# A change to a kernel

A Trainium2 kernel in raw Bass. Each change is traced through the code before it is run; then its result is given, and at the end why.

## The inputs

The reference program's inputs, by name, type and shape:

~~~text
x: float32 [12500, 64]
src: int32 [400000]
dst: int32 [400000]
edge_attr_32: float32 [400000, 32]
L0_gnn_u: float32 [16, 32]
L0_gnn_W1: float32 [192, 64]
L0_gnn_b1: float32 [64]
L0_gnn_W2: float32 [160, 64]
L0_gnn_b2: float32 [64]
L1_gnn_W1: float32 [64, 64]
L1_gnn_b1: float32 [64]
L1_gnn_We1: float32 [32, 64]
L1_gnn_be1: float32 [64]
L1_gnn_bias1: float32 [64]
L1_gnn_W2: float32 [64, 64]
L1_gnn_b2: float32 [64]
L1_gnn_We2: float32 [32, 64]
L1_gnn_be2: float32 [64]
L1_gnn_bias2: float32 [64]
L1_gnn_g1: float32 [64]
L1_gnn_beta1: float32 [64]
L1_gnn_g2: float32 [64]
L1_gnn_beta2: float32 [64]
~~~

## The kernel

This version passes the check below. Parts that the changes do not touch are left out, as marked.

~~~python
import concourse.bass as bass
from concourse import mybir
from contextlib import ExitStack
N, E, P, F, C, G = 12500, 400000, 128, 64, 32, 32
TILES = E // P
S = 5
STEPS = TILES // S
RING = 4
HEAD = 1 + RING
ITERS = (STEPS - HEAD) // RING
assert STEPS == HEAD + ITERS * RING
USES = [len(range(u, STEPS, RING)) for u in range(RING)]
NB = -(-N // P)
NPAD = NB * P
GB = 7
NG = NB // GB
# ... lines 17 to 33 stand in the diff
    ctx = ExitStack()
    with ctx:
        def sb(name, shape, dt=fp32):
            return ctx.enter_context(nc.sbuf_tensor(name, shape, dt))
        def ps(name, shape):
            return ctx.enter_context(nc.psum_tensor(name, shape, fp32))
        def sem(name):
            return ctx.enter_context(nc.semaphore(name))
        def dram(name, shape, dt=fp32):
# ... lines 43 to 58 stand in the diff
        wrap = sb("wrap", [P, P])
        ones = sb("ones", [P, P])
# ... lines 61 to 68 stand in the diff
        w_glob = [sb(f"w_glob{l}", [G + 1, F]) for l in range(2)]
# ... lines 70 to 76 left out
        first = sb("first", [P, NB + 1])
        last = sb("last", [P, NB])
        degree = sb("degree", [P, NB])
# ... lines 80 to 103 stand in the diff
        xflat = xn[:, :, :].rearrange("p b f -> p (b f)")
        tile_rows = xflat[:, 0:2 * GB * P].bitcast(i32).rearrange("p (h q e) -> p h q e", h=2, e=P)
        is_less = xflat[:, 2 * GB * P:3 * GB * P].rearrange("p (q e) -> p q e", e=P)
        xt = sb("xt", [F, 2, GB * P])
# ... lines 108 to 145 stand in the diff
        m14 = sb("m14", [P, 5, 2 * GB])
# ... lines 147 to 150 left out
        pre_ps = ps("pre_ps", [P, 2, 512])
        sum_ps = ps("sum_ps", [P, 4, 512])
        turn_ps = sum_ps[:, 2:4, :]
        out_ps = ps("out_ps", [P, 512])
        stat_ps = ps("stat_ps", [P, 512])
        turn = turn_ps.rearrange("p h n -> p (h n)")
        pre_wide = pre_ps[:, :, :].rearrange("p h n -> p (h n)")
# ... lines 158 to 160 left out
        xt_in = [sem(f"xt_in{h}") for h in range(2)]
# ... lines 162 to 174 stand in the diff
        act_step = sem("act_step")
# ... lines 176 to 181 left out
        first_known = sem("first_known")
# ... lines 183 to 222 stand in the diff
        cat_turned = [sem(f"cat_turned{l}") for l in range(3)]
# ... lines 224 to 249 left out
            def wait(self):
                self.engine.wait_ge(self.own, self.base + self.n)
            def link(self, ins):
                self.note(ins)
                self.wait()
        def loop(engine, times, body, count=None, per=None):
# ... lines 256 to 284 left out
            def loads(self, l, each=16):
                return (self.turn + l * USES[self.slot]) * each + each
            def pair_loads(self, l=0):
                return (self.turn + l * USES[self.pair]) * 16 + 16
        def pipeline(engine, body, lead=0, lag=0):
            for n in range(-lead, HEAD):
                body(Step(0, n))
            tail = -(-lead // RING) or 1
            with engine.Fori(1, ITERS + 1 - tail) as i:
                for j in range(1, RING + 1):
                    body(Step(i, j))
            for n in range(STEPS - tail * RING, STEPS + lag):
                body(Step(0, n))
        def wait(engine, on, value):
            if not isinstance(value, int) or value > 0:
                engine.wait_ge(on, value)
        def column(table, k):
            return table[:, bass.ds(k, 1)]
        def over(row, shape, axis):
            return row.unsqueeze(axis).to_broadcast(shape)
        block = ctx.enter_context(nc.Block())
        def wait_for_table(engine, l):
            if l == 0:
                engine.wait_ge(b_out[1], 16 * NG // 2)
            else:
                engine.wait_ge(table_out[l - 1], 16 * (NG, NG // 2)[l - 1])
# ... lines 311 to 320 stand in the diff
            sp.dma_start(tile_firsts[:, :], a["first_steps"].rearrange("(q c) -> q c", c=PER)).then_inc(firsts_in, 16)
            loads = [
# ... lines 323 to 354 left out
            sp.wait_ge(ab_kept, NG)
            store_b(sp, NG - 1)
            def load_index(m):
                sp.dma_start(index[:, m.slot:m.slot + m.both, :], a["src_steps"][bass.ds(m.number, m.both), :, :]
# ... lines 359 to 376 stand in the diff
            sp.wait_ge(pad_out, 16)
            for h in range(2):
                sp.wait_ge(b_out[h], 16 * NG // 2)
            for l in range(3):
                if l:
                    wait_for_table(sp, l)
                def steps(at, l=l):
                    m = at + 6
                    early = l == 0 and isinstance(m.number, int) and m.number < RING
                    if m.real and m.opens_pair and not early:
                        for u in range(2):
                            wait(sp, rows_in[l][m.slot + u], m.turn * (16 * S))
                        load_index(m)
                    m = at + 5
                    if l == 0 and m.real:
                        wait(sp, pre_done, m.number - RING + 1)
                        sp.reg_load(rank_regs, tile_ranks[:, bass.ds(m.number * S, S)])
                        for s in range(S):
# ... lines 395 to 400 stand in the diff
                        sp.dma_start(eat[:, m.slot:m.slot + m.both, :, :],
# ... lines 402 to 420 stand in the diff
                            if g >= 2:
# ... lines 422 to 424 left out
                        if g >= 2:
                            sp.wait_ge(x1_made, g - 1)
                            b0 = (g - 2) * GB
# ... lines 428 to 441 left out
            sp.dma_start(out[(NB - 1) * P:N, :], conv[0:REST, NB - 1, :]).then_inc(out_done, 16)
            sp.wait_ge(out_done, 16 * (NG // 2 + 1))
        @block.gpsimd
        def _(pool):
            for m in (tri, ident, before, shift, wrap, ones):
                nc.gpsimd.memset(m[:, :], 0.0 if m in (ident, shift, wrap) else 1.0).then_inc(pool_step, 1)
            nc.gpsimd.memset(unreal[:, :], -1.0).then_inc(pool_step, 1)
            exact = dict(allow_small_or_imprecise_dtypes=True)
# ... lines 450 to 460 stand in the diff
                                              (wrap, ALU.not_equal, 1.0, P - 1, 1, -1),
                                              (unreal, ALU.is_ge, 0.0, -REST, 1, 0)):
                nc.gpsimd.affine_select(out=m[:, :], in_=m[:, :], compare_op=op, fill=fill, base=base,
                                        pattern=[[st, P]], channel_multiplier=ch).then_inc(consts, 1)
            pool.wait_ge(tile_known, 1)
            dst_rows = a["dst_rows"]
            for g in range(NG):
                if g >= 2:
                    pool.wait_ge(rows_compared, g - 1)
                for q in range(GB):
                    b = g * GB + q
                    nc.gpsimd.indirect_dma_start(
                        tile_rows[:, g % 2, q, :], None, dst_rows[:, :],
                        bass.IndirectOffsetOnAxis(ap=tile_of[:, b:b + 1], axis=0)).then_inc(tile_rows_in[g % 2], 16)
            pool.wait_ge(place_known, 1)
            pool.wait_ge(ab_kept, NG)
            pool.wait_ge(term_low, NG)
            for b in range(NB):
# ... lines 479 to 489 stand in the diff
                def steps(at, l=l):
                    wait(pool, added if l == 0 else tile_summed[l],
                         (at.number - RING + 1) * (1 if l == 0 else S))
                    pool.wait_ge(index_in[at.pair], at.pair_loads(l))
                    pool.nop(nofuse=True)
                    for s in range(S):
                        to = message[:, at.slot, s, 0:F] if l == 1 else rows[:, at.slot, s, :]
                        nc.gpsimd.indirect_dma_start(
                            to, None, source_table[l][:, :],
# ... lines 499 to 514 stand in the diff
                        for q in range(GB):
                            nc.gpsimd.indirect_dma_start(
# ... lines 517 to 521 left out
        def _(pe):
# ... lines 523 to 545 left out
            pe.wait_ge(first_known, 1)
            mm(stat_ps[:, 0:NB], shift[:, :], first[:, 0:NB], start=True, stop=False)
            mm(stat_ps[:, 0:NB], wrap[:, :], first[:, 1:NB + 1], start=False, stop=True).then_inc(last_ps, 1)
# ... lines 549 to 628 stand in the diff
                        pe.wait_ge(cat_made[l], g + 1)
                        if not (peeled and h == 0):
                            pe.wait_ge(cat_t_made[l], g)
                        for q in range(GB):
                            one = nc.tensor.transpose(turn[0:CAT, q * P:(q + 1) * P], cat[:, h, q, :], ident[:, :])
                        one.then_inc(cat_turned[l], 1)
# ... lines 635 to 669 left out
        def _(act):
            copy = nc.scalar.copy
            for g in range(NG):
# ... lines 673 to 678 left out
                copy(terms_b[:, g * GB:(g + 1) * GB, 0:F], of[:, :, 0:F]).then_inc(term_high, 1)
                if g >= 2:
                    act.wait_ge(b_out[h], 16 * (g // 2))
                copy(b_rows[:, h, :, :], of[:, :, F:P]).then_inc(ab_kept, 1)
                act.wait_ge(term_rest, g + 1)
# ... lines 684 to 711 stand in the diff
                        act.wait_ge(cat_turned[l], g + 1)
                        if not peeled:
                            act.wait_ge(node_out[l], i * 2 + h - 1)
                        copy(cat_t[:, h, :], turn[0:CAT, 0:GB * P]).then_inc(cat_t_made[l], 1)
# ... lines 716 to 743 left out
        def _(dve):
# ... lines 745 to 747 left out
            def after_norm(src, centre, result, m, n, var_sem, dev_sem, done, g):
# ... lines 749 to 756 left out
                V.tensor_tensor(result, centre, over(m[:, 4, :], wide, 2), ALU.mult).then_inc(done, 1)
            def prefix():
# ... lines 759 to 761 left out
                link(V.tensor_tensor(t[3][:, :], t[3][:, :], stat_ps[:, 128:128 + NB], ALU.add))
            V.memset(w_edge[:, :], 0.0)
# ... lines 764 to 770 stand in the diff
            dve.wait_ge(consts, N_CONSTS)
            link(V.tensor_scalar(tf[0][:, :], tile_firsts[:, :], 7, None, ALU.arith_shift_right))
            link(V.tensor_scalar(tf[1][:, :], tile_firsts[:, :], P - 1, None, ALU.bitwise_and))
            V.tensor_tensor(oh_hi, over(along[0:ROWS, 0:NB], [ROWS, PER, NB], 1), over(tf[0][:, :], [ROWS, PER, NB], 2),
# ... lines 775 to 791 stand in the diff
            V.tensor_copy(glob_b[0:G, :], glob[:, 0:1].to_broadcast([G, P])).then_inc(globals_ready, 1)
# ... lines 793 to 803 stand in the diff
# ... lines 804 to 812 left out
                    link(V.tensor_tensor(is_less, tile_rows[:, h, :, :],
                                         over(node[:, bass.ds(g * GB, GB)], [P, GB, P], 2), ALU.is_lt))
# ... lines 815 to 896 stand in the diff
                    blocks = bass.ds(g * GB, GB)
                    dve.wait_ge(fetched_in[l][h], i * (16 * GB) + 16 * GB)
                    mask = some[:, blocks]
                    if l == 0:
                        V.tensor_tensor(cat[:, h, :, 0:F], fetched[:, h, :, 0:F], over(mask, [P, GB, F], 2),
                                        ALU.mult).then_inc(cat_made[l], 1)
# ... lines 903 to 964 left out
            def result(i, peeled):
                pair = bass.ds(i * 2 * GB, 2 * GB)
                yy, zz = (v[:, :, :, :].rearrange("p h q f -> p (h q) f") for v in (y, z))
                link(V.tensor_tensor(yy, conv[:, pair, :], over(gain[:, :], [P, 2 * GB, F], 1), ALU.mult))
                link(V.tensor_tensor(yy, yy, over(rows_b[:, 5, :], [P, 2 * GB, F], 1), ALU.add))
# ... lines 970 to 976 stand in the diff
    import concourse.bacc as bacc
    from concourse.bass_utils import run_bass_kernel_spmd as run
    x, src, dst, ea = (np.ascontiguousarray(inputs[n]) for n in ("x", "src", "dst", "edge_attr_32"))
# ... lines 980 to 988 left out
    arrays["edge_steps"] = np.ascontiguousarray(tiles.transpose(0, 2, 1, 3))
# ... lines 990 to 999 left out
~~~

## The check

Each version is built for the chip and then run in the instruction-level simulator with its race detector on. The run must end, and the outputs must be finite and agree with the reference within bounds. A version can fail by a data race, a semaphore race, a deadlock, NaN or inf, wrong values, a read of memory that it has not written, or a refusal by the build. The simulator fills memory that was never written with NaN and refuses most reads of bytes that still belong to an earlier tile.

## Change 1, to the kernel above

~~~diff
--- before.py
+++ after.py
@@ -17,17 +17,15 @@
 GW = GB * F
 REST = N - (NB - 1) * P
 PARTS = 3
-AT = PARTS * F // 2
-WIN = AT + 4
+WIN = PARTS * F // 2
 STACK = 3
-BESIDE = (([0], [], []), ([], [0, 1], [2]), ([], [2], [3, 4]), ([3], [], []), ([], [3, 4], [5, 6]))
+SPAN = NPAD + P
 W0 = F + C
 CAT = F + C + 2
 ROWS = 125
 PER = TILES // ROWS
 SCRATCH = 3 * PER * P
 EPS = 1e-5
-ROUND = 1.5 * (1 << 23)
 def build(nc, a, out):
     fp32, i32, bf16 = mybir.dt.float32, mybir.dt.int32, mybir.dt.bfloat16
     ALU, ACT, AX = mybir.AluOpType, mybir.ActivationFunctionType, mybir.AxisListType
@@ -43,16 +41,12 @@
             return nc.dram_tensor(name, shape, dt).ap()
         source_table = [dram(f"source_table{l}", (NPAD, F)) for l in range(3)]
         ranked = dram("ranked", (NPAD + P, WIN))
-        rank_table = dram("rank_table", (NPAD, 1), i32)
         first_rank = dram("first_rank", (ROWS, PER), i32)
-        goes_on_table = dram("goes_on_table", (TILES, P))
+        place_rows = dram("place_rows", (TILES, P), bf16)
         width = [F, W0, F]
-        sums = [dram(f"sums{l}", (STEPS * P * S, width[l])) for l in range(3)]
+        sums = [dram(f"sums{l}", (NPAD, width[l])) for l in range(3)]
         along = sb("along", [P, P])
         tri = sb("tri", [P, P])
-        upto = sb("upto", [P, P])
-        upto_b = sb("upto_b", [P, P], bf16)
-        along_b = sb("along_b", [P, P], bf16)
         ident = sb("ident", [P, P])
         before = sb("before", [P, P])
         shift = sb("shift", [P, P])
@@ -61,8 +55,6 @@
         unreal = sb("unreal", [P, P])
         node = sb("node", [P, NB])
         lane = sb("lane", [P, 1])
-        step_edge = sb("step_edge", [P, STEPS])
-        tile_edge = sb("tile_edge", [P, S, 2])
         eps = sb("eps", [P, 1])
         w_ab = sb("w_ab", [F, 2 * F])
         w_edge = sb("w_edge", [STACK * C, STACK * F])
@@ -80,24 +72,28 @@
         some = sb("some", [P, NB])
         rank = sb("rank", [P, NB])
         t = [sb(f"t{n}", [P, NB]) for n in range(6)]
-        ti = [sb(f"ti{n}", [P, NB], i32) for n in range(2)]
         tile_of = sb("tile_of", [P, NB], i32)
         place = sb("place", [P, NB], i32)
-        sum_row = sb("sum_row", [P, NB], i32)
         rank_i = sb("rank_i", [P, NB], i32)
         tile_firsts = sb("tile_firsts", [ROWS, PER], i32)
         tile_behind = sb("tile_behind", [ROWS, PER], i32)
-        tf = [sb(f"tf{n}", [ROWS, PER], i32) for n in range(4)]
+        tf = [sb(f"tf{n}", [ROWS, PER], i32) for n in range(2)]
+        moves = sb("moves", [ROWS, PER])
+        moves_upto = sb("moves_upto", [ROWS, PER])
+        row_moves = sb("row_moves", [ROWS, 1])
         tile_rank = sb("tile_rank", [ROWS, PER], i32)
         xn = sb("xn", [P, NB, F])
-        terms = sb("terms", [P, NB, WIN])
-        conv = terms[:, :, :].rearrange("p b w -> p (b w)")[:, 0:NB * F].rearrange("p (b f) -> p b f", f=F)
+        by_rank = sb("by_rank", [P, SPAN])
+        terms = by_rank[:, 0:NB * WIN].rearrange("p (b w) -> p b w", b=NB)
         edge_cat = sb("edge_cat", [P, NB, C + 2])
-        run_start = sb("run_start", [P, TILES])
+        edge_place = sb("edge_place", [P, TILES])
         scratch = sb("scratch", [P, SCRATCH])
         dst_i = scratch[0:ROWS, 0:PER * P].bitcast(i32)
-        edge_no = scratch[0:ROWS, PER * P:2 * PER * P]
-        starts = scratch[0:ROWS, 2 * PER * P:3 * PER * P]
+        places_b = scratch[0:ROWS, 0:PER * P // 2].bitcast(bf16)
+        starts = scratch[0:ROWS, PER * P:2 * PER * P]
+        starts_upto = scratch[0:ROWS, 2 * PER * P:3 * PER * P]
+        conv = scratch[:, 0:NB * F].rearrange("p (b f) -> p b f", f=F)
+        tile_ranks = scratch[0:1, NB * F:NB * F + TILES].bitcast(i32)
         onehots = xn[0:ROWS, :, :].rearrange("p b f -> p (b f)")
         oh_hi = onehots[:, 0:PER * NB].rearrange("p (c h) -> p c h", h=NB)
         oh_lo = onehots[:, PER * NB:PER * (NB + P)].rearrange("p (c l) -> p c l", l=P)
@@ -108,38 +104,28 @@
         b_rows = sb("b_rows", [P, 2, GB, F])
         index = sb("index", [P, RING, S], i32)
         rows = sb("rows", [P, RING, S, F])
-        goes_on = sb("goes_on", [1, RING, S * P])
         at = 0
         def part(n, parts=P):
             nonlocal at
             at += n
             return scratch[0:parts, at - n:at]
         eat = part(RING * 2 * P, STACK * C).rearrange("p (u n e) -> p u n e", u=RING, n=2)
-        ea = part(RING * S * C).rearrange("p (u s c) -> p u s c", u=RING, s=S)
         window = part(RING * S * WIN).rearrange("p (u s w) -> p u s w", u=RING, s=S)
+        place_row = part(RING * S * P // 2).bitcast(bf16).rearrange("p (u n) -> p u n", u=RING)
         spread = part(S * P).bitcast(bf16).rearrange("p (u s e) -> p u s e", u=2, s=S)
-        begun = part(S * P // 2).bitcast(bf16).rearrange("p (s e) -> p s e", s=S)
-        unended = part(S * P // 2).bitcast(bf16).rearrange("p (s e) -> p s e", s=S)
-        reach_b = part(S * P).bitcast(bf16).rearrange("p (u s e) -> p u s e", u=2, s=S)
-        plain = part(2 * S * F).rearrange("p (u s f) -> p u s f", u=2, s=S)
-        bounds = part(S * 2).rearrange("p (s w) -> p s w", s=S)
-        tile_ranks = part(TILES, 1).bitcast(i32)
-        assert at <= SCRATCH
-        reach = sb("reach", [P, 2, S, P])
+        assert at <= NB * F and NB * F + TILES <= SCRATCH
+        hit = sb("hit", [P, 2, S, P])
         summed_in = sb("summed_in", [P, 2, S, F])
         message = sb("message", [P, RING, S, W0])
-        kept = sb("kept", [P, RING, S, W0])
         node_idx = sb("node_idx", [P, 2, GB], i32)
         fetched = sb("fetched", [P, 2, GB, W0])
         cat = sb("cat", [P, 2, GB, CAT])
-        message_b = message[:, :, :, :].rearrange("p u s w -> p (u s w)").bitcast(bf16)\
-            .rearrange("p (u s w) -> p u s w", u=RING, s=S)
         window_b = window.rearrange("p u s w -> p (u s w)").bitcast(bf16)\
             .rearrange("p (u s w) -> p u s w", u=RING, s=S)
-        terms_b = terms[:, :, :].rearrange("p b w -> p (b w)").bitcast(bf16).rearrange("p (b w) -> p b w", b=NB)
+        terms_b = by_rank[:, 0:NB * WIN].bitcast(bf16).rearrange("p (b w) -> p b w", b=NB)
         def within(of, at, n, parts=P):
             return of[:, :, :, :].rearrange("p u s w -> p (u s w)")[0:parts, at:at + n]
-        cat_t = within(kept, 0, 2 * GB * P, CAT).rearrange("p (h n) -> p h n", h=2)
+        cat_t = sb("cat_t", [CAT, 2, GB * P])
         y = within(message, 0, 2 * GW).rearrange("p (h q f) -> p h q f", h=2, q=GB)
         z = within(message, 2 * GW, 2 * GW).rearrange("p (h q f) -> p h q f", h=2, q=GB)
         m7 = sb("m7", [P, 5, GB])
@@ -162,13 +148,11 @@
         xn_in = sem("xn_in")
         tile_rows_in = [sem(f"tile_rows_in{h}") for h in range(2)]
         b_out = [sem(f"b_out{h}") for h in range(2)]
-        rank_out = sem("rank_out")
         pad_out = sem("pad_out")
         ranked_out = sem("ranked_out")
-        tile_rank_in = sem("tile_rank_in")
         first_rank_out = sem("first_rank_out")
         ranks_in = sem("ranks_in")
-        goes_on_out = sem("goes_on_out")
+        places_out = sem("places_out")
         consts = sem("consts")
         pool_step = sem("pool_step")
         dve_step = sem("dve_step")
@@ -183,40 +167,40 @@
         last_ps = sem("last_ps")
         some_known = sem("some_known")
         rank_ps = sem("rank_ps")
-        rank_known = sem("rank_known")
         place_known = sem("place_known")
         globals_ready = sem("globals_ready")
         ab_done = sem("ab_done")
         ab_kept = sem("ab_kept")
-        starts_turned = sem("starts_turned")
-        run_kept = sem("run_kept")
-        goes_on_made = sem("goes_on_made")
+        moves_known = sem("moves_known")
+        row_moves_ps = sem("row_moves_ps")
+        tile_rank_known = sem("tile_rank_known")
+        places_known = sem("places_known")
+        places_b_made = sem("places_b_made")
+        places_turned = sem("places_turned")
+        places_kept = sem("places_kept")
         cleared = sem("cleared")
-        sum_row_known = sem("sum_row_known")
         slot = range(RING)
         index_in = {u: sem(f"index_in_{u}") for u in (0, 2)}
         rows_in = [[sem(f"rows_in{l}_{u}") for u in slot] for l in range(3)]
-        goes_on_in = {u: sem(f"goes_on_in_{u}") for u in (0, 2)}
         eat_in = {u: sem(f"eat_in_{u}") for u in (0, 2)}
         ea_in = [sem(f"ea_in_{u}") for u in slot]
         window_in = [sem(f"window_in_{u}") for u in slot]
+        place_row_in = [sem(f"place_row_in_{u}") for u in slot]
         spread_made = sem("spread_made")
-        reach_made = [sem(f"reach_made{l}") for l in range(3)]
+        hit_made = [sem(f"hit_made{l}") for l in range(3)]
+        by_rank_cleared = sem("by_rank_cleared")
         pre_done = sem("pre_done")
         added = sem("added")
-        message_made = [sem(f"message_made{l}") for l in range(2)]
-        bounds_made = sem("bounds_made")
-        high_made = sem("high_made")
-        rest_made = sem("rest_made")
-        mid_made = sem("mid_made")
+        message_made = sem("message_made")
         term_high = sem("term_high")
         term_rest = sem("term_rest")
         term_mid = sem("term_mid")
         term_low = sem("term_low")
-        begun_made = sem("begun_made")
         tile_summed = [sem(f"tile_summed{l}") for l in range(3)]
-        tile_kept = [sem(f"tile_kept{l}") for l in range(3)]
-        sums_out = [sem(f"sums_out_{u}") for u in slot]
+        tile_added = [sem(f"tile_added{l}") for l in range(3)]
+        rank_turned = [sem(f"rank_turned{l}") for l in range(3)]
+        rank_kept = [sem(f"rank_kept{l}") for l in range(3)]
+        sums_out = [[sem(f"sums_out{l}_{h}") for h in range(2)] for l in range(3)]
         idx_copied = [sem(f"idx_copied{l}") for l in range(3)]
         fetched_in = [[sem(f"fetched_in{l}_{h}") for h in range(2)] for l in range(3)]
         cat_made = [sem(f"cat_made{l}") for l in range(3)]
@@ -311,10 +295,9 @@
         def store_b(sp, g):
             sp.dma_start(source_table[0][g * GB * P:(g + 1) * GB * P, :].rearrange("(b p) f -> p b f", p=P),
                          b_rows[:, g % 2, :, :]).then_inc(b_out[g % 2], 16)
-        def store_sums(engine, l, m):
-            engine.wait_ge(tile_kept[l], (m.number + 1) * S)
-            to = sums[l][bass.ds(m.number * (P * S), P * S), :].rearrange("(p s) w -> p s w", s=S)
-            engine.dma_start(to, kept[:, m.slot, :, 0:width[l]]).then_inc(sums_out[m.slot], 16)
+        def turned(g):
+            to = (turn, pre_wide)[g % 2]
+            return to[:, 0:GB * P].rearrange("p (q w) -> p q w", w=P)
         @block.sync
         def _(sp):
             rank_regs = [ctx.enter_context(sp.register(f"rank{s}")) for s in range(S)]
@@ -359,18 +342,16 @@
                              .rearrange("k p s -> p k s")).then_inc(index_in[m.slot], 16)
             for n in range(0, RING, 2):
                 load_index(Step(0, n))
-            sp.wait_ge(goes_on_made, 1)
-            sp.dma_start(goes_on_table.rearrange("(q c) e -> q (c e)", c=PER), starts).then_inc(goes_on_out, 16)
-            sp.wait_ge(rank_known, 1)
-            sp.dma_start(rank_table.rearrange("(p b) o -> p (b o)", p=P), rank_i[:, :]).then_inc(rank_out, 16)
+            sp.wait_ge(places_b_made, 1)
+            sp.dma_start(place_rows.rearrange("(q c) e -> q (c e)", c=PER), places_b).then_inc(places_out, 16)
             sp.dma_start(ranked[NPAD:NPAD + P, :], cat[:, 0, 0:2, :].rearrange("p q w -> p (q w)")[:, 0:WIN]).then_inc(pad_out, 16)
             sp.wait_ge(first_known, 1)
             sp.dma_start(xn[:, :, :], a["x"].rearrange("(b p) f -> p b f", p=P)).then_inc(xn_in, 16)
-            sp.wait_ge(tile_rank_in, 16 * PER)
+            sp.wait_ge(tile_rank_known, 1)
             sp.dma_start(first_rank, tile_rank[:, :]).then_inc(first_rank_out, 16)
             sp.wait_ge(first_rank_out, 16)
-            sp.wait_ge(run_kept, PER)
-            sp.wait_ge(goes_on_out, 16)
+            sp.wait_ge(places_kept, PER)
+            sp.wait_ge(places_out, 16)
             sp.dma_start(tile_ranks, first_rank.rearrange("q c -> (q c)").unsqueeze(0)).then_inc(ranks_in, 16)
             sp.wait_ge(ranks_in, 16)
             sp.wait_ge(ranked_out, 16 * NB)
@@ -395,6 +376,10 @@
                             r = sp.snap(rank_regs[s], min_val=0, max_val=NPAD)
                             sp.dma_start(window[:, m.slot, s, :], ranked[bass.ds(r, P), :])\
                                 .then_inc(window_in[m.slot], 16)
+                        wait(sp, spread_made, m.number - RING + 1)
+                        sp.dma_start(place_row[:, m.slot, :], place_rows[bass.ds(m.number * S, S), :]
+                                     .rearrange("s e -> (s e)").partition_broadcast(P))\
+                            .then_inc(place_row_in[m.slot], 16)
                     m = at + 4
                     if l == 0 and m.real and m.opens_pair:
                         wait(sp, pre_done, m.number - RING + 2)
@@ -402,19 +387,14 @@
                                      a["edge_t_steps"][bass.ds(m.number, m.both), :, :, :]
                                      .rearrange("k c n e -> c k n e")).then_inc(eat_in[m.slot], 16)
                     if l == 1 and m.real:
-                        wait(sp, message_made[l], m.number - RING + 1)
-                        sp.dma_start(ea[:, m.slot, :, :], a["edge_steps"][bass.ds(m.number, 1), :, :, :]
+                        wait(sp, tile_summed[l], (m.number - RING + 1) * S)
+                        sp.dma_start(message[:, m.slot, :, F:W0], a["edge_steps"][bass.ds(m.number, 1), :, :, :]
                                      .rearrange("k p s c -> (k p) s c")).then_inc(ea_in[m.slot], 16)
-                    m = at + 2
-                    if m.real and m.opens_pair:
-                        wait(sp, tile_summed[l], (m.number - RING + 2) * S)
-                        sp.dma_start(goes_on[:, m.slot:m.slot + m.both, :]
-                                     .rearrange("o k n -> o (k n)"), goes_on_table[bass.ds(m.number * S, m.both * S), :]
-                                     .rearrange("s e -> (s e)").unsqueeze(0)).then_inc(goes_on_in[m.slot], 16)
-                    m = at + -1
-                    if m.real and l:
-                        store_sums(sp, l, m)
-                pipeline(sp, steps, lead=6, lag=1)
+                pipeline(sp, steps, lead=6)
+                for g in range(NG):
+                    sp.wait_ge(rank_kept[l], g + 1)
+                    sp.dma_start(sums[l][g * GB * P:(g + 1) * GB * P, :].rearrange("(b p) w -> p b w", p=P),
+                                 fetched[:, g % 2, :, 0:width[l]]).then_inc(sums_out[l][g % 2], 16)
                 if l == 0:
                     for g in range(NG + 2):
                         if g < NG:
@@ -450,11 +430,6 @@
             nc.gpsimd.iota(along[:, :], pattern=[[1, P]], base=0, channel_multiplier=0, **exact).then_inc(consts, 1)
             nc.gpsimd.iota(node[:, :], pattern=[[P, NB]], base=0, channel_multiplier=1, **exact).then_inc(consts, 1)
             nc.gpsimd.iota(lane[:, :], pattern=[[1, 1]], base=0, channel_multiplier=1, **exact).then_inc(consts, 1)
-            nc.gpsimd.iota(step_edge[:, :], pattern=[[S * P, STEPS]], base=0, channel_multiplier=0, **exact)\
-                .then_inc(consts, 1)
-            nc.gpsimd.iota(tile_edge[:, :, :], pattern=[[P, S], [0, 2]], base=-(TILES - 1) * P, channel_multiplier=0,
-                           **exact).then_inc(consts, 1)
-            nc.gpsimd.iota(edge_no, pattern=[[1, PER * P]], base=0, channel_multiplier=0, **exact).then_inc(consts, 1)
             pool.wait_ge(pool_step, 7)
             for m, op, fill, base, ch, st in ((tri, ALU.is_ge, 0.0, 0, 1, -1), (ident, ALU.not_equal, 1.0, 0, 1, -1),
                                               (before, ALU.is_ge, 0.0, -1, -1, 1), (shift, ALU.not_equal, 1.0, -1, 1, -1),
@@ -479,11 +454,6 @@
                 nc.gpsimd.indirect_dma_start(
                     ranked[:, :], bass.IndirectOffsetOnAxis(ap=place[:, b:b + 1], axis=0),
                     terms[:, b, :], None).then_inc(ranked_out, 16)
-            pool.wait_ge(rank_out, 16)
-            for c in range(PER):
-                nc.gpsimd.indirect_dma_start(
-                    tile_rank[:, c:c + 1], None, rank_table[:, :],
-                    bass.IndirectOffsetOnAxis(ap=tf[3][:, c:c + 1], axis=0)).then_inc(tile_rank_in, 16)
             for h in range(2):
                 pool.wait_ge(b_out[h], 16 * NG // 2)
             for l in range(3):
@@ -499,16 +469,14 @@
                             bass.IndirectOffsetOnAxis(ap=index[:, at.slot, s:s + 1], axis=0))\
                             .then_inc(rows_in[l][at.slot], 16)
                 pipeline(pool, steps)
-                if l == 0:
-                    pool.wait_ge(sum_row_known, 1)
-                for u in slot:
-                    pool.wait_ge(sums_out[u], 16 * USES[u] * (l + 1))
+                for h in range(2):
+                    pool.wait_ge(sums_out[l][h], 16 * NG // 2)
                 def groups(i, peeled, l=l):
                     for h in range(2):
                         g = i * 2 + h
                         if not peeled:
                             pool.wait_ge(cat_made[l], i * 2 + h - 1)
-                        nc.gpsimd.tensor_copy(node_idx[:, h, :], sum_row[:, bass.ds(g * GB, GB)])\
+                        nc.gpsimd.tensor_copy(node_idx[:, h, :], rank_i[:, bass.ds(g * GB, GB)])\
                             .then_inc(idx_copied[l], 1)
                         pool.wait_ge(idx_copied[l], g + 1)
                         pool.nop(nofuse=True)
@@ -549,80 +517,60 @@
             pe.wait_ge(some_known, 1)
             mm(stat_ps[:, 128:128 + NB], before[:, :], some[:, :], start=True, stop=True)
             mm(stat_ps[:, 256:256 + NB], ones[:, :], some[:, :], start=True, stop=True).then_inc(rank_ps, 1)
-            pe.wait_ge(goes_on_made, 1)
+            pe.wait_ge(moves_known, 1)
+            mm(out_ps[0:ROWS, 0:1], tri[0:ROWS, 0:ROWS], moves_upto[:, PER - 1:PER], start=True, stop=True)\
+                .then_inc(row_moves_ps, 1)
+            pe.wait_ge(places_known, 1)
             for c in range(PER):
                 if c >= 2:
-                    pe.wait_ge(run_kept, c - 1)
+                    pe.wait_ge(places_kept, c - 1)
                 elif c == 0:
                     pe.wait_ge(ab_kept, NG)
-                nc.tensor.transpose(turn_ps[:, c % 2, 0:ROWS], edge_no[:, c * P:(c + 1) * P], ident[0:ROWS, 0:ROWS])\
-                    .then_inc(starts_turned, 1)
-            def nothing_behind(at, s):
-                return isinstance(at.number, int) and at.number == 0 and s == 0
-            def own_ready(at, l):
-                if l < 2:
-                    pe.wait_ge(message_made[l], at.number + 1)
-                if l:
-                    pe.wait_ge(rows_in[l][at.slot], at.loads(0, 16 * S))
-                pe.wait_ge(reach_made[l], at.number + 1)
-            def own(at, s, l):
-                w = width[l]
-                to = sum_ps[:, (at.j * S + s) % 4, 0:w]
-                first_tile = nothing_behind(at, s)
-                if l == 0:
-                    for c in range(PARTS):
-                        one = mm(to, reach_b[:, at.half, s, :], message_b[:, at.slot, s, c * F:(c + 1) * F],
-                                 start=(c == 0), stop=(first_tile and c == PARTS - 1))
-                else:
-                    one = mm(to, reach[:, at.half, s, :], (message if l == 1 else rows)[:, at.slot, s, 0:w],
-                             start=True, stop=first_tile)
-                if first_tile:
-                    one.then_inc(tile_summed[l], 1)
+                nc.tensor.transpose(turn_ps[:, c % 2, 0:ROWS], starts[:, c * P:(c + 1) * P], ident[0:ROWS, 0:ROWS])\
+                    .then_inc(places_turned, 1)
+            def before_relu(m):
+                pe.wait_ge(eat_in[m.pair], m.pair_loads())
+                wait(pe, added, m.number - 1)
+                pe.wait_ge(spread_made, m.number + 1)
+                pe.wait_ge(window_in[m.slot], m.loads(0, 16 * S))
+                for q in range(0, S, STACK):
+                    n = min(STACK, S - q)
+                    mm(pre_ps[:, m.half, q * F:(q + n) * F], eat[0:n * C, m.slot, q // STACK, :],
+                       w_edge[0:n * C, 0:n * F], start=True, stop=False)
+                    for s in range(q, q + n):
+                        for c in range(PARTS):
+                            one = mm(pre_ps[:, m.half, s * F:(s + 1) * F], spread[:, m.half, s, :],
+                                     window_b[:, m.slot, s, c * F:(c + 1) * F], start=False,
+                                     stop=(c == PARTS - 1 and s == q + n - 1))
+                one.then_inc(pre_done, 1)
             for l in range(3):
                 w = width[l]
                 def steps(at, l=l, w=w):
-                    ahead = at + 2
-                    has_pre = l == 0 and ahead.real
-                    if has_pre:
-                        pe.wait_ge(eat_in[ahead.pair], ahead.pair_loads())
-                        wait(pe, added, ahead.number - 1)
-                    if at.real:
-                        pe.wait_ge(goes_on_in[at.pair], at.pair_loads(l))
-                        if l:
-                            own_ready(at, l)
+                    if l == 0 and (at + 2).real:
+                        before_relu(at + 2)
+                    if not at.real:
+                        return
+                    if l == 0:
+                        pe.wait_ge(message_made, at.number + 1)
+                    else:
+                        pe.wait_ge(rows_in[l][at.slot], at.loads(0, 16 * S))
+                        if l == 1:
+                            pe.wait_ge(ea_in[at.slot], at.loads(0))
+                    pe.wait_ge(hit_made[l], at.number + 1)
                     for s in range(S):
-                        if at.real:
-                            if l:
-                                own(at, s, l)
-                            if not nothing_behind(at, s):
-                                pe.wait_ge(tile_kept[l], at.number * S + s)
-                                behind = kept[0:1, at.slot, s - 1, 0:w] if s else kept[0:1, (at + -1).slot, S - 1, 0:w]
-                                mm(sum_ps[:, (at.j * S + s) % 4, 0:w], goes_on[:, at.slot, s * P:(s + 1) * P], behind,
-                                   start=False, stop=True).then_inc(tile_summed[l], 1)
-                        if l == 0:
-                            edges_of, terms_of, own_of = BESIDE[s]
-                            if has_pre:
-                                for q in edges_of:
-                                    n = min(STACK, S - q)
-                                    mm(pre_ps[:, ahead.half, q * F:(q + n) * F], eat[0:n * C, ahead.slot, q // STACK, :],
-                                       w_edge[0:n * C, 0:n * F], start=True, stop=False)
-                                if s == 1:
-                                    pe.wait_ge(spread_made, ahead.number + 1)
-                                for q in terms_of:
-                                    for c in range(PARTS):
-                                        ahead_one = mm(pre_ps[:, ahead.half, q * F:(q + 1) * F],
-                                                       spread[:, ahead.half, q, :],
-                                                       window_b[:, ahead.slot, q, c * F:(c + 1) * F], start=False,
-                                                       stop=(c == PARTS - 1 and q in (STACK - 1, S - 1)))
-                            for q in own_of:
-                                of = at + q // S
-                                if of.real:
-                                    if q == S:
-                                        own_ready(of, l)
-                                    own(of, q % S, l)
-                    if has_pre:
-                        ahead_one.then_inc(pre_done, 1)
+                        wait(pe, tile_added[l], at.number * S + (s - 3))
+                        mm(sum_ps[0:w, (at.j * S + s) % 4, 0:P], (message if l < 2 else rows)[:, at.slot, s, 0:w],
+                           hit[:, at.half, s, :], start=True, stop=True).then_inc(tile_summed[l], 1)
                 pipeline(pe, steps, lead=2 if l == 0 else 0)
+                pe.wait_ge(tile_added[l], TILES)
+                for g in range(NG):
+                    if g >= 2:
+                        pe.wait_ge(rank_kept[l], g - 1)
+                    for q in range(GB):
+                        b0 = (g * GB + q) * P
+                        one = nc.tensor.transpose(turned(g)[:, q, 0:w], by_rank[0:w, b0:b0 + P], ident[0:w, 0:w])
+                    one.then_inc(rank_turned[l], 1)
+                pe.wait_ge(rank_kept[l], NG)
                 def groups(i, peeled, l=l):
                     for h in range(2):
                         g = i * 2 + h
@@ -684,28 +632,18 @@
                 copy(terms_b[:, g * GB:(g + 1) * GB, F:2 * F], y[:, h, :, :]).then_inc(term_mid, 1)
             for l in range(3):
                 w = width[l]
-                def steps(at, l=l, w=w):
-                    m = at + 1
-                    if at.real:
-                        wait(act, sums_out[at.slot], at.loads(l) - 16)
-                    for s in range(S):
-                        if at.real:
-                            act.wait_ge(tile_summed[l], at.number * S + s + 1)
-                            copy(kept[:, at.slot, s, 0:w], sum_ps[:, (at.j * S + s) % 4, 0:w])\
-                                .then_inc(tile_kept[l], 1)
-                        if l == 0 and s == 0 and m.real:
-                            act.wait_ge(added, m.number + 1)
-                            wait(act, message_made[0], m.number - 1)
-                            nc.scalar.activation(plain[:, m.half, :, :], summed_in[:, m.half, :, :], ACT.Relu)
-                        if l == 0 and s == 1 and m.real:
-                            nc.scalar.activation(message_b[:, m.slot, :, 0:F], summed_in[:, m.half, :, :], ACT.Relu)\
-                                .then_inc(high_made, 1)
-                        if l == 0 and s == 3 and m.real:
-                            act.wait_ge(rest_made, m.number + 1)
-                            copy(message_b[:, m.slot, :, F:2 * F], plain[:, m.half, :, :]).then_inc(mid_made, 1)
-                        if l == 0 and s == 2 and (at + -1).real:
-                            store_sums(act, l, at + -1)
-                pipeline(act, steps, lead=1 if l == 0 else 0, lag=1 if l == 0 else 0)
+                def steps(at):
+                    act.wait_ge(added, at.number + 1)
+                    wait(act, tile_summed[0], (at.number - RING + 1) * S)
+                    nc.scalar.activation(message[:, at.slot, :, 0:F], summed_in[:, at.half, :, :], ACT.Relu)\
+                        .then_inc(message_made, 1)
+                if l == 0:
+                    pipeline(act, steps)
+                for g in range(NG):
+                    act.wait_ge(rank_turned[l], g + 1)
+                    if g >= 2:
+                        act.wait_ge(sums_out[l][g % 2], 16 * (g // 2))
+                    copy(fetched[:, g % 2, :, 0:w], turned(g)[:, :, 0:w]).then_inc(rank_kept[l], 1)
                 def groups(i, peeled, l=l):
                     for h in range(2):
                         g = i * 2 + h
@@ -764,7 +702,6 @@
             V.memset(cat[:, :, :, :], 0.0).then_inc(cleared, 1)
             V.memset(eps[:, :], EPS)
             V.memset(first[:, NB:NB + 1], float(E))
-            V.memset(terms[:, :, AT + 2:WIN], 0.0)
             V.memset(edge_cat[:, :, C + 1:C + 2], 1.0)
             V.memset(glob_b[G:G + 1, :], 1.0)
             dve.wait_ge(firsts_in, 16)
@@ -775,17 +712,12 @@
                             ALU.is_equal)
             V.tensor_tensor(oh_lo, over(along[0:ROWS, :], [ROWS, PER, P], 1), over(tf[1][:, :], [ROWS, PER, P], 2),
                             ALU.is_equal).then_inc(hot, 1)
-            link(V.scalar_tensor_tensor(tf[3][:, :], tf[1][:, :], float(NB), tf[0][:, :], ALU.mult, ALU.add))
             dve.wait_ge(counted, 1)
             V.tensor_copy(t[0][:, :], stat_ps[:, 0:NB]).then_inc(counts_kept, 1)
             dve.wait_ge(prefixed, 1)
             prefix()
             link(V.tensor_scalar(t[4][:, :], t[3][:, :], -1.0, 0.0, ALU.add, ALU.max))
             V.tensor_copy(tile_of[:, :], t[4][:, :]).then_inc(tile_known, 1)
-            V.tensor_copy(along_b[:, :], along[:, :])
-            link(V.scalar_tensor_tensor(upto[:, :], along[:, :], 1.0, tri[:, :], ALU.add, ALU.mult))
-            link(V.tensor_scalar(upto[:, :], upto[:, :], -1.0, None, ALU.add))
-            V.tensor_copy(upto_b[:, :], upto[:, :])
             dve.wait_ge(weights_in, 16 * N_WEIGHTS)
             for l in range(2):
                 V.tensor_tensor(w_cat[l][W0:W0 + 1, :], w_cat[l][W0:W0 + 1, :], w_be[W0:W0 + 1, l, :], ALU.add)
@@ -793,11 +725,17 @@
             dve.wait_ge(dst_in, 32)
             d3 = dst_i.rearrange("q (c e) -> q c e", e=P)
             s3 = starts.rearrange("q (c e) -> q c e", e=P)
-            V.memset(s3[:, :, 0:1], 1.0)
+            u3 = starts_upto.rearrange("q (c e) -> q c e", e=P)
+            V.tensor_tensor(moves[:, :], tile_behind[:, :], d3[:, :, P - 1], ALU.not_equal)
+            V.memset(s3[:, :, 0:1], 0.0)
             link(V.tensor_tensor(s3[:, :, 1:P], d3[:, :, 1:P], d3[:, :, 0:P - 1], ALU.not_equal))
-            link(V.tensor_tensor(starts, starts, edge_no, ALU.mult))
-            link(V.tensor_tensor_scan(edge_no, starts, starts, 0.0, ALU.max, ALU.max))
-            V.tensor_tensor(s3, d3, over(tile_behind[:, :], [ROWS, PER, P], 2), ALU.is_equal).then_inc(goes_on_made, 1)
+            link(V.tensor_tensor_scan(starts_upto, starts, starts, 0.0, ALU.add, ALU.max))
+            V.tensor_tensor(s3, u3, over(u3[:, :, 0], [ROWS, PER, P], 2), ALU.subtract).then_inc(places_known, 1)
+            dve.wait_ge(places_known, 1)
+            V.tensor_copy(places_b, starts).then_inc(places_b_made, 1)
+            link(V.tensor_tensor(moves[:, :], moves[:, :], s3[:, :, P - 1], ALU.add))
+            V.tensor_tensor_scan(moves_upto[:, :], moves[:, :], moves[:, :], 0.0, ALU.add, ALU.max)\
+                .then_inc(moves_known, 1)
             def compare(i, peeled):
                 for h in range(2):
                     g = i * 2 + h
@@ -815,82 +753,69 @@
                     V.tensor_reduce(t[5][:, bass.ds(g * GB, GB)], is_less, AX.X, ALU.add).then_inc(rows_compared, 1)
             loop(dve, NG // 2, compare, count)
             dve.wait_ge(rows_compared, NG)
-            link(V.scalar_tensor_tensor(first[:, 0:NB], t[4][:, :], float(P), t[5][:, :], ALU.mult, ALU.add))
-            V.tensor_copy(terms[:, :, AT:AT + 1], first[:, 0:NB].unsqueeze(2)).then_inc(first_known, 1)
+            V.scalar_tensor_tensor(first[:, 0:NB], t[4][:, :], float(P), t[5][:, :], ALU.mult, ALU.add)\
+                .then_inc(first_known, 1)
             dve.wait_ge(last_ps, 1)
             link(V.tensor_copy(last[:, :], stat_ps[:, 0:NB]))
             link(V.tensor_tensor(degree[:, :], last[:, :], first[:, 0:NB], ALU.subtract))
             V.tensor_scalar(some[:, :], degree[:, :], 1.0, None, ALU.min).then_inc(some_known, 1)
-            V.tensor_copy(terms[:, :, AT + 1:AT + 2], last[:, :].unsqueeze(2))
             V.tensor_copy(edge_cat[:, :, C:C + 1], degree[:, :].unsqueeze(2))
             dve.wait_ge(rank_ps, 1)
             prefix()
-            V.tensor_copy(rank_i[:, :], t[3][:, :]).then_inc(rank_known, 1)
+            V.tensor_copy(rank_i[:, :], t[3][:, :])
             link(V.scalar_tensor_tensor(t[4][:, :], node[:, :], t[2][:, NB - 1:NB], t[3][:, :], ALU.add, ALU.subtract))
             link(V.tensor_tensor(t[5][:, :], t[3][:, :], t[4][:, :], ALU.subtract))
             link(V.tensor_tensor(t[5][:, :], t[5][:, :], some[:, :], ALU.mult))
             V.tensor_tensor(place[:, :], t[5][:, :], t[4][:, :], ALU.add).then_inc(place_known, 1)
-            by_tile = run_start[:, :].rearrange("p (q c) -> p c q", c=PER)
+            dve.wait_ge(row_moves_ps, 1)
+            link(V.tensor_copy(row_moves[:, :], out_ps[0:ROWS, 0:1]))
+            V.tensor_scalar(tile_rank[:, :], moves_upto[:, :], -1.0, row_moves[:, 0:1], ALU.mult, ALU.add)\
+                .then_inc(tile_rank_known, 1)
+            by_tile = edge_place[:, :].rearrange("p (q c) -> p c q", c=PER)
             for c in range(PER):
-                dve.wait_ge(starts_turned, c + 1)
-                V.tensor_scalar(by_tile[:, c, :], turn_ps[:, c % 2, 0:ROWS], -float(c * P), None, ALU.add)\
-                    .then_inc(run_kept, 1)
-            link(V.tensor_scalar(ti[0][:, :], first[:, 0:NB], float(E - 1), None, ALU.min))
-            link(V.tensor_scalar(ti[1][:, :], ti[0][:, :], P - 1, None, ALU.bitwise_and))
-            link(V.tensor_tensor(t[0][:, :], ti[0][:, :], ti[1][:, :], ALU.subtract))
-            link(V.tensor_scalar(t[1][:, :], t[0][:, :], -1.0 / P, float(TILES - 1), ALU.mult, ALU.add))
-            link(V.tensor_scalar(t[2][:, :], t[1][:, :], -float(S // 2), 1.0 / S, ALU.add, ALU.mult))
-            link(V.tensor_scalar(t[2][:, :], t[2][:, :], ROUND, None, ALU.add))
-            link(V.tensor_scalar(t[2][:, :], t[2][:, :], -ROUND, None, ALU.add))
-            link(V.scalar_tensor_tensor(t[3][:, :], t[2][:, :], float(P * S - S), t[1][:, :], ALU.mult, ALU.add))
-            V.scalar_tensor_tensor(sum_row[:, :], ti[1][:, :], float(S), t[3][:, :], ALU.mult, ALU.add)\
-                .then_inc(sum_row_known, 1)
+                dve.wait_ge(places_turned, c + 1)
+                V.tensor_copy(by_tile[:, c, :], turn_ps[:, c % 2, 0:ROWS]).then_inc(places_kept, 1)
+            add_regs = [ctx.enter_context(dve.register(f"add_rank{s}")) for s in range(S)]
             for l in range(3):
-                def steps(at, l=l):
-                    m = at + 1
+                w = width[l]
+                if l == 0:
+                    dve.wait_ge(ranked_out, 16 * NB)
+                    dve.wait_ge(places_kept, PER)
+                    dve.wait_ge(ranks_in, 16)
+                V.memset(by_rank[:, :], 0.0).then_inc(by_rank_cleared, 1)
+                def steps(at, l=l, w=w):
+                    o, m = at + 3, at + 1
+                    if at.real:
+                        dve.reg_load(add_regs, tile_ranks[:, bass.ds(at.number * S, S)])
+                    if l == 0 and o.real:
+                        dve.wait_ge(place_row_in[o.slot], o.loads(0))
+                        wait(dve, pre_done, o.number - 1)
+                        V.tensor_scalar(spread[:, o.half, :, :].rearrange("p s e -> p (s e)"), place_row[:, o.slot, :],
+                                        lane[:, 0:1], None, ALU.is_equal).then_inc(spread_made, 1)
                     if l == 0 and m.real:
                         dve.wait_ge(pre_done, m.number + 1)
                         dve.wait_ge(rows_in[0][m.slot], m.loads(0, 16 * S))
-                        wait(dve, high_made, m.number - 1)
+                        wait(dve, message_made, m.number - 1)
                         V.tensor_tensor(summed_in[:, m.half, :, :].rearrange("p s f -> p (s f)"),
                                         pre_ps[:, m.half, 0:S * F],
                                         rows[:, m.slot, :, :].rearrange("p s f -> p (s f)"), ALU.add)\
                             .then_inc(added, 1)
                     if m.real:
                         wait(dve, tile_summed[l], (m.number - 1) * S)
-                        to, of = (reach_b, upto_b) if l == 0 else (reach, upto)
+                        V.tensor_tensor(hit[:, m.half, :, :], over(along[:, :], [P, S, P], 1),
+                                        over(edge_place[:, bass.ds(m.number * S, S)], [P, S, P], 2), ALU.is_equal)\
+                            .then_inc(hit_made[l], 1)
+                    if at.real:
                         for s in range(S):
-                            one = V.tensor_scalar(to[:, m.half, s, :], of[:, :], column(run_start, m.number * S + s),
-                                                  None, ALU.is_ge)
-                        one.then_inc(reach_made[l], 1)
-                    if l == 1 and m.real:
-                        dve.wait_ge(ea_in[m.slot], m.loads(0))
-                        wait(dve, tile_summed[l], (m.number - RING + 1) * S)
-                        V.tensor_scalar(message[:, m.slot, :, F:W0], ea[:, m.slot, :, :], 1.0, None, ALU.mult)\
-                            .then_inc(message_made[l], 1)
-                    n = at + 3
-                    if l == 0 and n.real:
-                        wait(dve, spread_made, n.number)
-                        dve.wait_ge(window_in[n.slot], n.loads(0, 16 * S))
-                        V.scalar_tensor_tensor(bounds, window[:, n.slot, :, AT:AT + 2], column(step_edge, n.number),
-                                               tile_edge[:, :, :], ALU.add, ALU.add).then_inc(bounds_made, 1)
-                        dve.wait_ge(bounds_made, n.number + 1)
-                        for s in range(S):
-                            V.tensor_scalar(begun[:, s, :], along_b[:, :], bounds[:, s, 0:1], None, ALU.is_ge)
-                            one = V.tensor_scalar(unended[:, s, :], along_b[:, :], bounds[:, s, 1:2], None, ALU.is_lt)
-                        one.then_inc(begun_made, 1)
-                    if l == 0 and m.real:
-                        dve.wait_ge(high_made, m.number + 1)
-                        V.tensor_tensor(plain[:, m.half, :, :], plain[:, m.half, :, :], message_b[:, m.slot, :, 0:F],
-                                        ALU.subtract).then_inc(rest_made, 1)
-                    if l == 0 and n.real:
-                        dve.wait_ge(begun_made, n.number + 1)
-                        wait(dve, pre_done, n.number - 1)
-                        V.tensor_tensor(spread[:, n.half, :, :], begun, unended, ALU.mult).then_inc(spread_made, 1)
-                    if l == 0 and m.real:
-                        dve.wait_ge(mid_made, m.number + 1)
-                        V.tensor_tensor(message_b[:, m.slot, :, 2 * F:3 * F], plain[:, m.half, :, :],
-                                        message_b[:, m.slot, :, F:2 * F], ALU.subtract).then_inc(message_made[0], 1)
+                            r = dve.snap(add_regs[s], min_val=0, max_val=NPAD)
+                            at_rank = by_rank[0:w, bass.ds(r, P)]
+                            dve.wait_ge(tile_summed[l], at.number * S + s + 1)
+                            if isinstance(at.number, int) and at.number == 0 and s == 0:
+                                dve.wait_ge(by_rank_cleared, l + 1)
+                            else:
+                                dve.wait_ge(tile_added[l], at.number * S + s)
+                            V.tensor_tensor(at_rank, at_rank, sum_ps[0:w, (at.j * S + s) % 4, 0:P], ALU.add)\
+                                .then_inc(tile_added[l], 1)
                 pipeline(dve, steps, lead=3 if l == 0 else 1)
                 def inputs_of(i, h, l):
                     g = i * 2 + h
@@ -970,7 +895,7 @@
                 link(V.tensor_tensor(yy, yy, xn[:, pair, :], ALU.add))
                 after_norm(yy, zz, conv[:, pair, :], m14, 2 * GB, last_var_made, last_dev_made, final_made, i)
             loop(dve, NG // 2, result, count)
-N_CONSTS = 12
+N_CONSTS = 9
 N_WEIGHTS = 28
 def kernel(**inputs):
     import numpy as np
~~~

### Trace

1. Hunks in order.
- Constants: `WIN` = 96, `SPAN` = 12672; `AT`, `BESIDE`, `ROUND` go.
- DRAM: `place_rows` (bf16) replaces `goes_on_table`; `sums` now has `NPAD` rows, by rank.
- Five constant tiles go.
- `by_rank` [P, SPAN] holds `terms`; `conv`, `tile_ranks`, `places_b`, `starts_upto` become views of `scratch`.
- `place_row`, `hit`, a separate `cat_t`; `kept`, `ea`, `goes_on` go.
- Semaphores swapped; `sums_out` per layer and half.
- `turned(g)` alternates `turn` and `pre_wide`.
- SP: stores `places_b`, loads `place_row`, loads edge attributes straight into `message`, stores `fetched` to `sums`.
- Pool: three iotas and the rank gather go; gathers by `rank_i`.
- PE: `row_moves` matmul into `out_ps`, `before_relu`, one matmul per tile, rank transposes.
- ACT: one Relu per step, copies into `fetched`.
- DVE: `moves`, scans, `tile_rank`, `spread`, `hit`, adds into `by_rank` at a register offset; `N_CONSTS` = 9.

2. Numbers. TILES = 3125, STEPS = 625, ITERS = 155, NB = 98, NG = 14, PER = 25, SCRATCH = 9600. `consts`: three iotas plus six selects give 9. Parts: eat 1024, window 1920, place_row 1280, spread 640, total 4864 ≤ 6272; `tile_ranks` ends at 9397 ≤ 9600. `terms` needs 9408 ≤ 12672; the largest offset 12544 + 128 = 12672 fits.

3. Space per partition. Growth: `by_rank` 50688 against 39200 (+11488), `cat_t` +7168. Removed: `kept` 7680, `goes_on` 10240, `step_edge` 2500, `ti` and `sum_row` 1176, `upto` tiles 1024. The total falls by about 4 KB.

4. Aliases in `scratch`. `places_b` (words 0–1599) overlays `dst_i`. The copy follows `dve.wait_ge(places_known, 1)`, and both readers of `d3` precede the `link` on `not_equal`. Do the ring parts overwrite `starts` (3200–6399) or `places_b` early? SP waits `places_kept, PER` and `places_out, 16` before `tile_ranks` and the pipeline; DVE waits `ranks_in` before `spread`. `tile_ranks` lies on `starts_upto` (6400–9599), last read by the instruction raising `places_known`, which precedes the transposes that `places_kept` follows. `conv` (0–6271) overlays parts used only in layer 0; its first writers are left out.

5. DVE prologue. Is `moves` written before it is read? `V.tensor_tensor(moves, tile_behind, d3[..., P-1], not_equal)` has no increment, but two `link` waits on later DVE instructions come before `moves + s3`. The Trainium skill, "VectorE: DVE Perf Modes", measures that a semaphore or one intervening instruction removes the stale read. `s3` is rewritten after the linked scan. `moves_upto` reaches `tile_rank` through `moves_known` → matmul → `row_moves_ps`. `out_ps[0:125, 0:1]` is read only after that wait; other users of `out_ps` are left out. The scans use `add` then `max` on values ≥ 0: a running sum.

6. Value of `tile_rank`. `tri` keeps 1 where partition − column ≥ 0, so output m sums row totals k ≥ m; subtracting the inclusive scan gives the moves of all rows after (q, c). That is a rank only if `first_steps` lists tiles in descending order. The removed iota base `-(TILES - 1) * P`, `t[1] = (TILES-1) - t0/P` and the carry from tile s−1 show the reversed order. Then `tile_behind` is the first dst of the next tile in edge order (old `goes_on`), `moves` = boundary change + last place, and the sum over earlier edge tiles is the rank of the first dst. For the final edge tile its own `moves` enters no rank. Places ≤ 127 are exact in bf16.

7. `tile_rank` to SP: `tile_rank_known` → store → `first_rank_out` → load → `ranks_in`. Written before read.

8. Clearing `by_rank` over `terms`. Layer 0 waits `ranked_out, 16 * NB` = 1568, all scatters, which followed `term_low`. Layers 1 and 2: the PE transposes of layer l−1 read `by_rank`; the chain `rank_turned` → `rank_kept` → `sums_out` → `fetched_in` reaches DVE's `dve.wait_ge(fetched_in[l][h], ...)` in the groups of layer l−1, before the memset. The first add waits `by_rank_cleared, l + 1`.

9. `sum_ps` ring. Bank (j·5+s)%4; head steps use `Step(0, n)`, and RING·S = 20 keeps the phase. Tile T waits `tile_added ≥ T − 3`, so tile T−4 on that bank is added: T = 4 waits 1, T = 3124 waits 3121. DVE waits `tile_summed ≥ T+1` and `tile_added ≥ T` for overlapping windows. Banks 2–3 are `turn_ps`: DVE waits `places_kept, PER` before `hit`, PE waits `hit_made`. For l ≥ 1 the previous ACT read of `turn` (`cat_t_made`) is covered by PE waits in lines left out. The first `pre_ps` matmul follows `spread_made`, behind `ranked_out`.

10. Deadlock in layer 0? DVE at step n: spread n+3 needs `pre_done ≥ n+2` (step n+1, made by PE at step n−1, needing `added ≥ n`, given at DVE n−2). `summed_in` n+1 needs `message_made ≥ n`. `hit` n+1 needs `tile_summed ≥ 5n` from PE step n−1, whose waits `tile_added ≤ 5n−4` are met in DVE step n−1. PE at n: `before_relu(n+2)` needs `added ≥ n+1` and `spread_made ≥ n+3`, both from DVE n−1. SP for step m waits `pre_done ≥ m−3`, `spread_made ≥ m−3`; those depend on earlier loads only. Lead trips: DVE at −3 makes spread 0, PE at −2 runs `before_relu(0)`. No cycle.

11. Ring reuse. `place_row` slot m: `spread_made ≥ m−3` frees step m−4. `spread` half: `pre_done ≥ o−1` frees o−2. `message` slot: ACT waits `tile_summed[0] ≥ (n−3)·5`; in layer 1 both SP and Pool wait the same on `tile_summed[1]` and write disjoint columns. At layer 1's start SP passes `wait_for_table(sp, l)`; the users of `y` in between are left out. `ea_in` and `place_row_in` use one semaphore per slot, one DMA in flight each.

12. Rank turn. `turned(g)`: seven 128-word chunks, w ≤ 96, none crossing a bank. PE waits `tile_added, TILES`, then `rank_kept ≥ g−1`. ACT waits `sums_out[l][g%2] ≥ 16·(g//2)` before overwriting `fetched`; Pool waits 112 on both halves before gathering into `fetched`. At g < 2 of layer l ≥ 1, DVE's earlier reads of `fetched` precede its linked adds, which `rank_turned` follows. `pe.wait_ge(rank_kept[l], NG)` frees `turn` and `pre_wide`.

13. `rank_i` lost `rank_known`. Is Pool's copy ordered? Linked DVE instructions follow the write, then `place_known`, which Pool waits. All 12544 rows of `sums` are stored, and rank ≤ 12500, so no unwritten row is gathered; for l = 1 the gather width lies in lines left out.

14. Operands. The add has one PSUM input and an fp32 SBUF output at a register offset; the matmul output is 96 × 128 fp32 at most. `is_equal` takes an fp32 pointer scalar with bf16 data, which "DVE: scalar operands, raw-bit mode, write accounting and state across instructions" allows. `place_row` moves bf16 to bf16, no cast on SP. Five DVE registers are added; the Trainium skill does not say how many exist.

15. Weighing. No printed line gives a certain fault. The riskiest new access is the memset of `by_rank` over `terms`, closed by `dve.wait_ge(ranked_out, 16 * NB)`; next the `sum_ps` ring, closed by `tile_added`. Remaining risk lies in omitted lines around `conv`, `out_ps`, `y`, and in register use. A pass is forecast.

Verdict before the run: it passes the check (chance of passing: 62 in 100).

### Result

The version passed the check. It also gave the right result on a Trainium2 chip.

## Why change 1 passed

A near version failed with a data race:

~~~text
PsumBankConflict: PSUM bank conflict (core 0): DVE READ(stat_ps) and the earlier PE WRITE(stat_ps) both use PSUM bank 7, partitions 0-31, and nothing orders them: the earlier instruction is PE instruction #326 and engine DVE is only synchronized with PE instructions through #325.
Prior Instruction I-3443 :  PE Matmult wait:S[moves_known]>=1 out=[dt.float32@stat_ps_set+384:[[512, 125], [1, 1]]] in=[dt.float32@moves_upto_set+24:[[25, 125], [1, 1]], dt.float32@tri_set:[[128, 125], [1, 125]]] start_tensor_calc=True stop_tensor_calc=True tile_size=(128, 128) tile_position=(0, 0)  update:S[row_moves_ps]++1
[cut]
~~~

From that version to this one:

~~~diff
--- before.py
+++ after.py
@@ -519,5 +519,5 @@
             mm(stat_ps[:, 256:256 + NB], ones[:, :], some[:, :], start=True, stop=True).then_inc(rank_ps, 1)
             pe.wait_ge(moves_known, 1)
-            mm(stat_ps[0:ROWS, 384:385], tri[0:ROWS, 0:ROWS], moves_upto[:, PER - 1:PER], start=True, stop=True)\
+            mm(out_ps[0:ROWS, 0:1], tri[0:ROWS, 0:ROWS], moves_upto[:, PER - 1:PER], start=True, stop=True)\
                 .then_inc(row_moves_ps, 1)
             pe.wait_ge(places_known, 1)
@@ -769,5 +769,5 @@
             V.tensor_tensor(place[:, :], t[5][:, :], t[4][:, :], ALU.add).then_inc(place_known, 1)
             dve.wait_ge(row_moves_ps, 1)
-            link(V.tensor_copy(row_moves[:, :], stat_ps[0:ROWS, 384:385]))
+            link(V.tensor_copy(row_moves[:, :], out_ps[0:ROWS, 0:1]))
             V.tensor_scalar(tile_rank[:, :], moves_upto[:, :], -1.0, row_moves[:, 0:1], ALU.mult, ALU.add)\
                 .then_inc(tile_rank_known, 1)
~~~

The tightest place is the new `row_moves` matmul, whose PSUM bank must be free of DVE. PE issues it after `pe.wait_ge(moves_known, 1)`, directly behind the matmul that raises `rank_ps`. DVE raises `moves_known` early, before the `compare` loop. Once `rank_ps` fires, DVE runs `prefix()`, which reads `stat_ps[:, 128:128 + NB]`, while PE is already free to start the new matmul. `dve.wait_ge(row_moves_ps, 1)` comes only after `place_known`, too late to order those reads.

The near version wrote `stat_ps[0:ROWS, 384:385]`. `stat_ps` is [P, 512] fp32, exactly one bank. The message names that pair: the matmul waiting on `moves_known` (I-3443, PE #326) and a DVE read of `stat_ps` in bank 7, with DVE synchronized only through #325, which by program order is the `rank_ps` matmul. The read's id is cut, but between `dve.wait_ge(rank_ps, 1)` and `dve.wait_ge(row_moves_ps, 1)` only the second `prefix()` touches `stat_ps`.

The rule comes from the Trainium skill, "PSUM — Partial Sum Buffer": two engines on one bank × quadrant collide even at disjoint columns, and readers get wrong data. The message agrees.

This version writes `out_ps[0:ROWS, 0:1]`, a separate bank. Its only printed reader is the `tensor_copy` into `row_moves`, behind `row_moves_ps`. The earlier `stat_ps` matmuls stand in both versions; DVE reads behind `last_ps` and `rank_ps`, and PE's rank matmuls wait `some_known`, raised after the linked copy into `last`.

The trace in hindsight. Step 5 touched the deciding line, ordering the `out_ps` read behind `row_moves_ps`, but never asked why the matmul avoids `stat_ps`, which `prefix()` reads meanwhile; step 15 ranked the `by_rank` memset first. Step 10's counts hold: DVE step k adds step k+1 and so brings `added` to k+2, which gives n at DVE n−2 and n+1 at DVE n−1. Step 4 places `tile_ranks` on `starts_upto` alone; it begins at word 6272 and also covers the last 128 words of `starts`, whose readers precede `places_kept`, `places_out` and `tile_rank_known`, all waited by SP before the load. Step 1 says `tile_ranks` becomes a view of `scratch`; it already was one and only moves. Steps 4, 5, 9, 11 and 13 rested on left-out lines, step 6 on an inferred tile order. The run settles those and the register doubt of step 14.

To carry over. When a change adds a matmul into spare columns of a PSUM tensor in raw Bass, check whether another engine reads that bank before its wait on the new matmul's semaphore. Disjoint columns in one bank × quadrant do not separate the accesses; a separate bank or an earlier wait does.
